# A change to a kernel

A Trainium2 kernel in Tile. Each change is traced through the code before it is run; then its result is given, and at the end why.

## The inputs

From the reference program:

~~~python
kernel_name = 'mk_decoder_preln_d2_seqx_r4_5f9f77'
~~~

The reference program's inputs, by name, type and shape:

~~~text
x: float32 [8, 112, 512]
ctx_2048: float32 [8, 375, 512]
mask_BxS2_ik0: int32 [8, 375]
mask_BxS2_bk0: bool [8, 375]
L0_attn_wq: float32 [512, 512]
L0_attn_bq: float32 [512]
L0_attn_wk: float32 [512, 512]
L0_attn_bk: float32 [512]
L0_attn_wv: float32 [512, 512]
L0_attn_bv: float32 [512]
L0_attn_wo: float32 [512, 512]
L0_attn_bo: float32 [512]
L0_xattn_Wq: float32 [512, 512]
L0_xattn_bq: float32 [512]
L0_xattn_Wk: float32 [512, 512]
L0_xattn_bk: float32 [512]
L0_xattn_Wv: float32 [512, 512]
L0_xattn_bv: float32 [512]
L0_xattn_Wo: float32 [512, 512]
L0_xattn_bo: float32 [512]
L0_xattn_ln_gamma: float32 [512]
L0_xattn_ln_beta: float32 [512]
L0_xattn_residual_scale: float32 []
L0_ffn_ln1_w: float32 [512]
L0_ffn_ln2_w: float32 [512]
L0_ffn_Wq: float32 [512, 4096]
L0_ffn_Wk: float32 [512, 512]
L0_ffn_Wv: float32 [512, 512]
L0_ffn_Wo: float32 [4096, 512]
L0_ffn_Wr: float32 [512, 32]
L0_ffn_expert_bias: float32 [32]
L0_ffn_Wg: float32 [32, 512, 256]
L0_ffn_Wu: float32 [32, 512, 256]
L0_ffn_Wd: float32 [32, 256, 512]
L0_ffn_Wsg: float32 [512, 256]
L0_ffn_Wsu: float32 [512, 256]
L0_ffn_Wsd: float32 [256, 512]
L1_attn_Wq: float32 [512, 512]
L1_attn_Wk: float32 [512, 512]
L1_attn_Wv: float32 [512, 512]
L1_attn_Wo: float32 [512, 512]
L1_attn_learnable_bias: float32 [32, 256]
L1_attn_softmax_offset: float32 [32]
L1_xattn_norm_w: float32 [512]
L1_xattn_wq: float32 [512, 512]
L1_xattn_wk: float32 [512, 512]
L1_xattn_wv: float32 [512, 512]
L1_xattn_wo: float32 [512, 512]
L1_xattn_wg: float32 [512, 512]
L1_ffn_w_gate: float32 [2048, 512]
L1_ffn_w_up: float32 [2048, 512]
L1_ffn_w_down: float32 [512, 2048]
~~~

## The kernel

This version passes the check below. Parts that the changes do not touch are left out, as marked.

~~~python
from contextlib import ExitStack, contextmanager
from functools import partial
from itertools import chain
import numpy as np
import concourse.bass as bass
import concourse.tile as tile
from concourse import mybir
from concourse._compat import with_exitstack
from concourse.masks import make_causal_mask, make_identity
FP = mybir.dt.float32
BF = mybir.dt.bfloat16
U8 = mybir.dt.uint8
# ... lines 13 to 17 left out
P = 128
B, S, D = 8, 112, 512
S2 = 375
NT = B * S
NTT = NT // P
HALF = NT // 2
HB = B // 2
KC = D // P
NKC = 3
KEYS = S2 // NKC
TAIL = 96
EARLY = S2 - TAIL
NEXP, NI, TOPK = 32, 256, 8
# ... lines 31 to 33 left out
NROWS = 4
SLOTS_MIN = 66
SLOTS = -(-NBLK // NWB) * NWB
# ... lines 37 to 40 left out
def decoder(ctx: ExitStack, tc: tile.TileContext, a, out: bass.AP):
# ... lines 42 to 58 left out
    V, A, G, T = (Engine(e) for e in (nc.vector, nc.scalar, nc.gpsimd, nc.tensor))
    @contextmanager
    def in_order():
        Engine.pinned = True
        yield
        Engine.pinned = False
# ... lines 65 to 68 left out
    sm = ctx.enter_context(tc.tile_pool(name="sm", bufs=3))
    rowp = ctx.enter_context(tc.tile_pool(name="rowp", bufs=3))
    work = [None]
    ps = ctx.enter_context(tc.tile_pool(name="ps", bufs=2, space=PSUM))
    @contextmanager
    def phase(name, waits="pool"):
        with tc.tile_pool(name=name, bufs=1, reuse_waits=waits) as stay, tc.tile_pool(
            name=f"{name}w", bufs=2, reuse_waits=waits
# ... lines 77 to 79 left out
    bank = [ps.tile([P, 512], FP, tag=f"bank{i}", name=f"bank{i}", bufs=1) for i in range(8)]
# ... lines 81 to 84 left out
    def mm_ps():
        return bank[turn("mm")]
    def sc_ps():
        return bank[2 + turn("sc")]
    def tp_ps():
        return bank[4 + turn("tp")]
    def o_ps():
        return bank[6:]
    def one_mm_ps():
        return bank[0]
    def sums_ps():
        return bank[1]
    four = bank[2:4] + bank[6:]
    def four_heads(lhs, rhs, m, n):
        for c in range(KC):
            for j in range(4):
                rows = slice(32 * j, 32 * j + 32)
                T.matmul(four[j][:m, c * n : (c + 1) * n], lhs(c)[rows], rhs(c)[rows],
                                 start=True, stop=True)
        return [bank[:m, : KC * n].rearrange("p (c k) -> p c k", c=KC) for bank in four]
# ... lines 105 to 117 left out
    bq0, bk0, bq1, bk1, ln1w, ln2w, normw = (cols[:, 4 * i : 4 * i + 4] for i in range(7))
    shape_consts = const.tile([P, 4 * S + P + 12], FP, tag="shape_consts", name="shape_consts")
    nc.sync.dma_start(shape_consts, a["shape_consts"])
    cos0, sin0, cos1, sin1 = (shape_consts[:, i * S : (i + 1) * S] for i in range(4))
    rot1 = shape_consts[:, 4 * S : 4 * S + P]
    mask4 = shape_consts[:, 4 * S + P : 4 * S + P + 4]
    mask8 = shape_consts[:, 4 * S + P + 4 : 4 * S + P + 12]
    ident = const.tile([P, P], FP, tag="ident", name="ident")
    make_identity(nc, ident)
    causal = const.tile([S, S], FP, tag="causal", name="causal")
    make_causal_mask(nc, causal, NEG)
    eps = {}
    for e in (1e-5, 1e-10, 1e-11):
# ... lines 131 to 160 stand in the diff
    def transpose_tile(hT, src, t, weight=None):
        tp = tp_ps()
        for c in range(KC):
            T.transpose(tp[:, c * P : (c + 1) * P], src[:, c * P : (c + 1) * P], ident)
        dst = hT[:, :, t * P : (t + 1) * P]
        tpv = tp.rearrange("p (c q) -> p c q", c=KC)
        if weight is None:
            A.copy(dst, tpv)
        else:
            V.tensor_tensor(dst, tpv, weight.unsqueeze(2).to_broadcast([P, KC, P]), ALU.mult)
    def normed_rows(bufs=3):
        return rowp.tile([P, D], FP, tag="xn", name="xn", bufs=bufs)
    def layernorm_T(hT, root=rsqrt):
        for t in range(NTT):
            mvr = row_scales(x[t], root)
            xn = normed_rows()
            normed(xn, x[t], mvr)
            transpose_tile(hT, xn, t)
    def new_hT():
        return act.tile([P, KC, NT], FP, tag="hT", name="hT")
    def matmul_k(dst, lhs, rhs, n=KC):
        for k in range(n):
            T.matmul(dst, lhs(k), rhs(k), start=(k == 0), stop=(k == n - 1))
    def project_T(hT, w, c, half):
        pp = mm_ps()
        matmul_k(
            pp[:, :HALF],
            lambda k: w[:, k, c * P : (c + 1) * P],
            lambda k: hT[:, k, half * HALF : (half + 1) * HALF],
        )
        return pp[:, :HALF]
    def project_T_all(dst, hT, w, bias=None):
        for half in range(2):
# ... lines 194 to 207 left out
    def value_tile(rows, nh, dh, tag, chunks=1):
# ... lines 209 to 215 left out
        tp = tp_ps()
        for j in range(4):
            T.transpose(tp[:S, j * S : (j + 1) * S], s[:, j, :], ident[:S, :S])
        pT = work[0].tile([S, 4, S], FP, tag=tag, name=tag, bufs=3)
# ... lines 220 to 243 left out
    def project_rows(hT, w, t, n=KC):
        pp = mm_ps()
        matmul_k(pp, lambda k: hT[:, k, t * P : (t + 1) * P], lambda k: w[:, k, :], n)
        return pp
    def self_values(hT, w, b, va, nh, dh, bias=None):
        pp = mm_ps()
        matmul_k(pp[:S, :], lambda k: hT[:, k, b * S : (b + 1) * S], lambda k: w[:, k, :])
        src = pp[:S, :].rearrange("p (h e) -> p h e", e=dh)
# ... lines 252 to 257 left out
    def normed_exps(scores, scale, less, n):
        probs = []
        for j, sc in enumerate(scores):
            s = work[0].tile([S, KC, n], FP, tag="st", name="st", bufs=9)
            V.scalar_tensor_tensor(s, sc, -scale, less(j), ALU.mult, ALU.subtract)
            probs.append(s)
        for s in probs:
            mx = sm.tile([S, 4], FP, tag="mx", name="mx")
            V.tensor_reduce(mx, s, AX.X, ALU.min)
            for c in range(KC):
                A.activation(s[:, c, :], s[:, c, :], AF.Exp, bias=mx[:, c : c + 1], scale=-1.0)
            den = sm.tile([S, 4], FP, tag="den4", name="den4")
            V.tensor_reduce(den, s, AX.X, ALU.add)
            rec = sm.tile([S, 4], FP, tag="rec4", name="rec4")
            V.reciprocal(rec, den)
            G.tensor_tensor(s, s, rec.unsqueeze(2).to_broadcast([S, 4, n]), ALU.mult)
        return probs
    def turned_probs(s, n):
        tp = tp_ps()
        for c in range(KC):
            T.transpose(tp[:n, c * S : (c + 1) * S], s[:, c, :], ident[:S, :S])
        pT = work[0].tile([n, KC, S], FP, tag="pTt", name="pTt", bufs=6)
        A.copy(pT, tp[:n, : 4 * S].rearrange("p (c q) -> p c q", c=KC))
        return pT
    def averages(oT, b, pTs, va, pv):
        for c in range(KC):
            for j in range(4):
                h = 4 * c + j
                T.matmul(
                    pv[32 * j : 32 * j + 32, c * S : (c + 1) * S],
# ... lines 288 to 293 stand in the diff
            bv = load_row(p0, a["a0_bv"], "bv")
            bo = load_row(p0, a["a0_bo"], "bo")
            hT = new_hT()
            layernorm_T(hT)
            for t in range(NTT):
                G.tensor_tensor(x[t], x[t], bo, ALU.add)
            qT = p0.tile([P, KC, NT], FP, tag="qT", name="qT")
            kT = p0.tile([P, KC, NT], FP, tag="kT", name="kT")
            oT = p0.tile([P, KC, NT], FP, tag="oT", name="oT")
            def project(half):
                for dst, w, bias in ((qT, wq, bq0), (kT, wk_, bk0)):
                    for c in range(KC):
                        pp = project_T(hT, w, c, half)
                        A.activation(dst[:, c, half * HALF : (half + 1) * HALF], pp, AF.Identity,
                                     bias=bias[:, c : c + 1])
                        yield
            def project_out():
                for t in range(NTT):
                    while finished[0] * S < (t + 1) * P:
                        yield
                    V.tensor_tensor(x[t], x[t], project_rows(oT, wo, t), ALU.add)
                    yield
            def values(b):
                va = work[0].tile([S, D], FP, tag="va", name="va")
                pp = mm_ps()
                matmul_k(pp[:S, :], lambda k: hT[:, k, b * S : (b + 1) * S], lambda k: wv[:, k, :])
                V.tensor_tensor(va, pp[:S, :], bv[:S, :], ALU.add)
                return va
# ... lines 322 to 325 left out
            beside = chain(project(1), project_out())
            finished = [0]
            waiting = None
            for b in range(B):
                tok = slice(b * S, (b + 1) * S)
                scores = four_heads(lambda c: qT[:, c, tok], lambda c: kT[:, c, tok], S, S)
                probs = normed_exps(scores, 32.0**-0.5, lambda j: causal4, S)
                va = values(b)
                next(beside)
                if waiting is not None:
                    averages_of(oT, *waiting)
                    finished[0] = b
                next(beside)
                waiting = b, va, probs
            averages_of(oT, *waiting)
# ... lines 341 to 346 left out
        kT = work[0].tile([P, KC, S2], FP, tag="kTx", name="kTx", bufs=1)
# ... lines 348 to 379 left out
    def any_early():
        with tc.tile_pool(name="early", bufs=1) as tmp:
# ... lines 382 to 392 left out
        rows = tmp.tile([KEYS, 1], FP, tag="emr", name="emr")
        V.tensor_reduce(rows, mf.rearrange("p b k -> p (b k)"), AX.X, ALU.add)
        one = tmp.tile([KEYS, 1], FP, tag="emo", name="emo")
        G.memset(one, 1.0)
        pp = sc_ps()
# ... lines 398 to 415 left out
        for half in range(2):
# ... lines 417 to 428 left out
    def l0_cross_attention(early, y):
        wq, wk_, wv, wo = (load_w(a[n], n) for n in ("c0_wq", "c0_wk", "c0_wv", "c0_wo"))
        with phase("c0") as p0:
            qT = p0.tile([P, KC, NT], FP, tag="qT", name="qT")
# ... lines 433 to 440 left out
            def mask_terms(src, rows, n, name):
                mi = p0.tile([rows, n], I32, tag=f"{name}i", name=f"{name}i")
                with nc.allow_non_contiguous_dma(reason="one word of each key"):
                    nc.sync.dma_start(mi, src)
                mf = p0.tile([rows, n], FP, tag=f"{name}f", name=f"{name}f")
                V.tensor_copy(mf, mi)
                V.tensor_scalar(mf, mf, 0.5, None, ALU.is_gt)
                mbias = p0.tile([rows, n], FP, tag=f"{name}b", name=f"{name}b")
                V.tensor_scalar(mbias, mf, -1.0, 50.0, ALU.add, ALU.mult)
                mscale = p0.tile([rows, n], FP, tag=f"{name}s", name=f"{name}s")
# ... lines 451 to 454 left out
            layernorm_T(hT, rsqrt_newton)
            for b in range(B):
                ce = work[0].tile([P, KC, EARLY], FP, tag="cTe", name="cTe", bufs=1)
                nc.sync.dma_start(ce, a["ctxT"][b][:, :, :EARLY])
                V.tensor_reduce(cTt[:, b, :, TAIL : TAIL + 1].rearrange("p c o -> p (c o)"), ce,
                                AX.X, ALU.add)
            for t in range(NTT):
                G.tensor_tensor(x[t], x[t], beta, ALU.add)
# ... lines 463 to 487 stand in the diff
                qbd = work[0].tile([P, KC, 4, S], FP, tag="kbd", name="qbd", bufs=1)
                for c in range(KC):
                    block_diagonal(qbd[:, c], qT[:, c, b * S : (b + 1) * S], mask4, 4)
                return qbd
            def outputs(po):
                den = sm.tile([S, 16], FP, tag="den", name="den")
                for d, src in zip(halves(den), sums_of(po, 32, 16)):
                    V.tensor_scalar_mul(d, src, 1.0 + 1e-8)
                rec = sm.tile([S, 16], FP, tag="rec", name="rec")
                V.reciprocal(rec, den)
                return normed_outputs(po, 32, 16, rec)
            def finish(b, po):
                turn_outputs(oT, b, outputs(po), tp_ps())
            def from_last_keys(stay):
                mbias, mscale = mask_terms(
                    a["c0_mask"].rearrange("p (b k) -> p b k", k=NKC)[KEYS - TAIL :, :, NKC - 1],
                    TAIL, B, "mt",
                )
                bvs = stay.tile([TAIL + 1, D], FP, tag="bvs", name="bvs")
# ... lines 507 to 509 left out
                G.memset(far[TAIL:, :], -50.0)
                kT = stay.tile([P, KC, B, TAIL], FP, tag="kTt", name="kTt")
                tail_keys(kT, cTt, wk_, bk1)
                pTs = [stay.tile([TAIL + 1, KC, S], FP, tag=f"pTt{i}", name=f"pTt{i}")
                       for i in range(8)]
                for pT in pTs:
                    A.activation(pT[TAIL:].rearrange("p c q -> p (c q)"), far[TAIL:, :], AF.Exp)
                vas = [stay.tile([TAIL + 1, 16, 33], FP, tag=f"vat{i}", name=f"vat{i}")
                       for i in range(2)]
                for va in vas:
                    G.memset(va[:TAIL, :, 32:33], 1.0)
                    G.memset(va[TAIL:, :, 32:33], float(EARLY))
                po = bank[:2]
                def values(b):
                    va = vas[b % 2]
                    pp = tp_ps()[: TAIL + 1, :]
                    matmul_k(pp, lambda k: cTt[:, b, k, :], lambda k: wv[:, k, :])
                    V.tensor_tensor(
                        va[:, :, :32], pp.rearrange("p (h e) -> p h e", e=32),
                        bvs.rearrange("p (h e) -> p h e", e=32), ALU.add,
                    )
                    return va
                def average(b, va):
                    for j in range(4):
                        pT = pTs[4 * (b % 2) + j]
                        for c in range(KC):
                            h = 4 * c + j
# ... lines 537 to 545 stand in the diff
                    for j, sc in enumerate(scores):
                        pT = pTs[4 * (b % 2) + j][:TAIL]
                        V.tensor_scalar(pT, sc, -lim, lim, ALU.max, ALU.min)
                        A.activation(pT, pT, AF.Exp, bias=mbias[:, b : b + 1],
                                     scale=mscale[:, b : b + 1])
# ... lines 551 to 567 stand in the diff
                for b in range(B):
                    kT, cT = context_keys(b, wk_, bk1)
                    qbd = queries_by_head(b)
                    va = context_values(cT, wv, bv)
                    po = o_ps()
                    pending = None
                    for c in range(KC):
                        pT = work[0].tile([KEYS, NKC, 4, S], FP, tag="pTx", name="pTx", bufs=1)
                        for kc in range(NKC):
                            i = b * NKC + kc
                            sc = sc_ps()
                            T.matmul(
                                sc[:KEYS, : 4 * S], kT[:, c, kc * KEYS : (kc + 1) * KEYS],
                                qbd[:, c].rearrange("p j q -> p (j q)"), start=True, stop=True,
                            )
                            e = pT[:, kc].rearrange("p j q -> p (j q)")
                            V.tensor_scalar(e, sc[:KEYS, : 4 * S], -lim, lim, ALU.max, ALU.min)
                            A.activation(e, e, AF.Exp, bias=mbias[:, i : i + 1],
                                         scale=mscale[:, i : i + 1])
                        if pending is not None:
                            context_average(po, *pending, va)
# ... lines 589 to 602 stand in the diff
        outer = work[0]
        with tc.If(n < 1) as no_early:
            with tc.tile_pool(name=f"{name}s", bufs=1) as stay, tc.tile_pool(name=f"{name}t", bufs=2) as w:
                work[0] = w
                last_keys(stay)
        with no_early.Else():
            with tc.tile_pool(name=f"{name}a", bufs=2) as w:
                work[0] = w
# ... lines 611 to 619 stand in the diff
        return xn
    def l0_block(yp, y, hT, late):
        weights = tc.dram_tile([NEXP * P, 3 * KC * NI], FP, name="weights")
        accs = [tc.dram_tile([NT + P, D], FP, name=f"acc{i}") for i in range(2)]
        constants = []
        l0_block_attention(y, hT, late, weights,
                           lambda: constants.extend(expert_constants(yp, accs)))
        l0_block_experts(yp, y, weights, accs, constants)
    def rope_halves(dst, pp):
        src = pp.rearrange("p (b q) -> p b q", q=S)
        d = dst.rearrange("p (b q) -> p b q", q=S)
        V.tensor_tensor(d, src, cos0.unsqueeze(1).to_broadcast([P, HB, S]), ALU.mult)
        qs = work[0].tile([P, HB, S], FP, tag="qs", name="qs")
        for lo, hi in ((0, 64), (64, 0)):
            V.tensor_tensor(
                qs[lo : lo + 64], src[hi : hi + 64],
                sin0[lo : lo + 64].unsqueeze(1).to_broadcast([64, HB, S]), ALU.mult,
            )
        G.tensor_tensor(d, d, qs, ALU.add)
    def l0_block_attention(y, hT, late, weights, prepare):
        wk_, wv = load_w(a["f0_wk"], "f0_wk"), load_w(a["f0_wv"], "f0_wv")
        with phase("f0", "tile") as p0:
            kT = p0.tile([P, 4, NT], FP, tag="kT", name="kT")
            def new_queries(hg):
                qT = p0.tile([P, 4, NT], FP, tag="qT", name="qT", bufs=2)
                return qT, load_w(a["f0_wq"][hg], "f0_wq")
            def project_queries(qT, wq, i):
                half, j = i // 4, i % 4
                rope_halves(qT[:, j, half * HALF : (half + 1) * HALF], project_T(hT, wq, j, half))
            qT, wq = new_queries(0)
# ... lines 650 to 662 left out
            def probabilities(hg, qT, b):
                sc = sc_ps()
                tok = slice(b * S, (b + 1) * S)
                for j in range(4):
                    T.matmul(
                        sc[:S, j * S : (j + 1) * S], qT[:, j, tok], kT[:, hg // 2, tok],
                        start=True, stop=True,
                    )
                s = work[0].tile([S, 4, S], FP, tag="s", name="s", bufs=4)
                V.scalar_tensor_tensor(
                    s, sc[:S, : 4 * S].rearrange("p (j q) -> p j q", j=4),
                    128.0**-0.5, causal4, ALU.mult, ALU.add,
                )
                mx = sm.tile([S, 4], FP, tag="mx", name="mx")
                V.tensor_reduce(mx, s, AX.X, ALU.max)
                softmax_exp(s, mx)
                den = sm.tile([S, 4], FP, tag="den", name="den")
                V.tensor_reduce(den, s, AX.X, ALU.add)
                rec = sm.tile([S, 4], FP, tag="rec", name="rec")
                V.reciprocal(rec, den)
                G.tensor_tensor(s, s, rec.unsqueeze(2).to_broadcast([S, 4, S]), ALU.mult)
                return s
            outs = o_ps()
            def average(hg, oT, b, s):
                pT = transpose_probs(s, "pT")
                po = outs[b % 2]
                kv = hg // 2
                T.matmul(
                    po[:, : 4 * S], v[:, b, kv * P : (kv + 1) * P],
                    pT.rearrange("p j q -> p (j q)"), start=True, stop=True,
                )
                A.copy(
                    oT[:, :, b * S : (b + 1) * S], po[:, : 4 * S].rearrange("p (j q) -> p j q", j=4)
                )
            def project_out(oT, wo, t):
                V.tensor_tensor(y[t], y[t], project_rows(oT, wo, t), ALU.add)
# ... lines 699 to 704 left out
            waiting, finished = [], []
            for hg in range(8):
                wo = load_w(a["f0_wo"][hg], "f0_wo")
                oT = p0.tile([P, 4, NT], FP, tag="oT", name="oT", bufs=2)
                if hg < 7:
                    qT_next, wq = new_queries(hg + 1)
                else:
                    prepare()
                for b in range(B):
                    waiting.append((hg, oT, b, probabilities(hg, qT, b)))
                    gather_weights(hg * B + b, waiting[-1][3])
                    if hg < 7:
                        project_queries(qT_next, wq, b)
                    if len(waiting) > 2:
                        average(*waiting.pop(0))
                    if b < NTT:
                        finished.append((oT, wo, b))
                    if len(finished) > LAG:
                        project_out(*finished.pop(0))
                qT = qT_next
            for one in waiting:
                average(*one)
            for one in finished:
                project_out(*one)
    def rmsnorm_rows_T(hT, rows, src, weight):
        for t in range(NTT):
# ... lines 731 to 737 stand in the diff
            transpose_tile(hT, xn, t, weight)
    def expert_constants(pool, accs):
        wr = pool.tile([P, KC, NEXP], FP, tag="wr", name="wr")
        nc.sync.dma_start(wr, a["e0_wr"])
        ebias = pool.tile([P, NEXP], FP, tag="ebias", name="ebias")
        nc.sync.dma_start(ebias, a["e0_bias"].partition_broadcast(P))
        wgus = wp.tile([P, 2, KC, NI], FP, tag="w", name="wgus")
        wds = wp.tile([P, 2, D], FP, tag="w", name="wds")
# ... lines 746 to 749 left out
        G.memset(zero, 0.0)
# ... lines 751 to 753 left out
    def l0_block_experts(yp, y, weights, accs, constants):
        with phase("e0") as p0:
            hrows = tc.dram_tile([NT, D + NEXP], FP, name="hrows")
            wr, ebias, wgus, wds = constants
            def counted(name, rows, n, base, step, mult, dtype=FP):
                c = p0.tile([rows, n], dtype, tag=name, name=name)
                G.iota(c, pattern=[[step, n]], base=base, channel_multiplier=mult,
# ... lines 761 to 776 left out
            before = p0.tile([P, P], BF, tag="before", name="before")
# ... lines 778 to 828 left out
            def fill(n):
                for _ in range(n):
                    next(shared, None)
# ... lines 832 to 872 left out
                end = sm.tile([NEXP, 1], FP, tag="end", name="end")
# ... lines 874 to 970 left out
                tok = p0.tile([P, SLOTS], FP, tag="tok", name="tok")
# ... lines 972 to 981 left out
                wbuf.append(act.tile([P, 3, KC * NI], FP, tag="hT", name="wbh"))
# ... lines 983 to 1062 left out
            odd = yp.tile([P, NTT, D], FP, tag="y", name="odd")
            for t in range(NTT):
                nc.sync.dma_start(odd[:, t, :], accs[1][t * P : (t + 1) * P, :])
                V.tensor_tensor(x[t], x[t], odd[:, t, :], ALU.add)
    def gated(dst, wg, wu, hT, halves=(0, 1)):
        for half in halves:
            tok = slice(half * HALF, (half + 1) * HALF)
            pg, pu = mm_ps(), sc_ps()
            matmul_k(pg[:, :HALF], lambda k: wg[:, k, :], lambda k: hT[:, k, tok])
            matmul_k(pu[:, :HALF], lambda k: wu[:, k, :], lambda k: hT[:, k, tok])
            sg = work[0].tile([P, HALF], FP, tag="sg", name="sg")
            A.activation(sg, pg[:, :HALF], AF.Silu)
            V.tensor_tensor(dst[:, tok], sg, pu[:, :HALF], ALU.mult)
    def l1_self_attention():
        wq, wk_, wv, wo = (load_w(a[n], n) for n in ("a1_wq", "a1_wk", "a1_wv", "a1_wo"))
        with phase("a1") as p0:
            flip = p0.tile([S, S], FP, tag="flip", name="flip")
            G.memset(flip, 0.0)
            G.affine_select(
                out=flip, in_=flip, compare_op=ALU.not_equal, fill=1.0, base=1 - S,
                pattern=[[1, S]], channel_multiplier=1,
            )
# ... lines 1085 to 1091 stand in the diff
                )
                pp = sc_ps()
                T.matmul(pp[:S, : 4 * S], flip, rows.rearrange("p h k -> p (h k)"),
                         start=True, stop=True)
                V.tensor_copy(
                    dist[:, 4 * i : 4 * i + 4, :].rearrange("p h k -> p (h k)"), pp[:S, : 4 * S]
                )
            off_in = p0.tile([S, 32], FP, tag="off_in", name="off_in")
            nc.sync.dma_start(off_in, a["a1_off"].partition_broadcast(S))
            off = p0.tile([S, 2, 4, KC], FP, tag="off", name="off")
            V.tensor_copy(off, off_in.rearrange("p (c j i) -> p i j c", c=KC, j=4))
            less_off = off_in.rearrange("p (i j c) -> p i j c", i=2, j=4)
            V.tensor_scalar_mul(less_off, off, -1.0)
            parity = p0.tile([P, 2], FP, tag="parity", name="parity")
            V.tensor_reduce(parity, mask8.rearrange("p (j i) -> p i j", i=2), AX.X, ALU.add)
            vas = [[p0.tile([S, 16, 2, 16], FP, tag=f"va{n}{i}", name=f"va{n}{i}")
                    for i in range(2)] for n in range(2)]
            for va in vas:
                for i in range(2):
                    G.memset(va[i][:, :, 1 - i, :], 0.0)
            hT = new_hT()
            layernorm_T(hT)
# ... lines 1114 to 1228 stand in the diff
            gate = [p0.tile([P, D], FP, tag=f"g{t}", name=f"g{t}") for t in range(NTT)]
            cTt = tail_contexts(p0)
            mask = p0.tile([S, B, S2], U8, tag="mask", name="mask")
            nc.sync.dma_start(
                mask.rearrange("p b k -> p (b k)"), a["c1_mask"].partition_broadcast(S)
# ... lines 1234 to 1246 stand in the diff
            qT = p0.tile([P, KC, NT], FP, tag="qT", name="qT")
            oT = p0.tile([P, KC, NT], FP, tag="oT", name="oT")
            project_T_all(qT, hT, wq)
            def mask_of(b, lo, tag):
                mbias = work[0].tile([S, S2 - lo], FP, tag=tag, name=tag, bufs=2 if lo else 1)
                V.tensor_copy(mbias, mask[:, b, lo:])
                some = sm.tile([S, 1], FP, tag="some", name="some")
# ... lines 1254 to 1256 left out
            def finish(b, po, some):
                rec = sm.tile([S, 16], FP, tag="rec", name="rec")
# ... lines 1259 to 1261 left out
                attention_out(oT, b, po, 32, 16, rec)
            def from_last_keys(stay):
                kT = stay.tile([P, KC, B, TAIL], FP, tag="kTt", name="kTt")
                tail_keys(kT, cTt, wk_, None)
                waiting = None
                for b in range(B):
                    mbias, some = mask_of(b, EARLY, "mbt")
                    scores = four_heads(lambda c: qT[:, c, b * S : (b + 1) * S],
                                        lambda c: kT[:, c, b, :], S, TAIL)
                    less = mbias.unsqueeze(1).to_broadcast([S, KC, TAIL])
                    probs = normed_exps(scores, 32.0**-0.5, lambda j: less, TAIL)
                    if waiting is not None:
                        average(*waiting)
# ... lines 1275 to 1278 left out
                    waiting = b, va, probs
                average(*waiting)
            def average(b, va, probs):
                averages(oT, b, [turned_probs(s, TAIL) for s in probs], va, sums_ps())
# ... lines 1283 to 1289 left out
                    def probabilities(c):
                        s = work[0].tile([S, 4, S2], FP, tag="sx", name="sx")
                        for j in range(4):
                            rows = slice(32 * j, 32 * j + 32)
                            sc = sc_ps()
                            T.matmul(
                                sc[:S, :S2], qT[rows, c, tok], kT[rows, c, :], start=True, stop=True
                            )
                            V.scalar_tensor_tensor(
                                s[:, j, :], sc[:S, :S2], 32.0**-0.5, mbias, ALU.mult, ALU.add
                            )
                        mx = sm.tile([S, 4], FP, tag="mx", name="mx")
                        V.tensor_reduce(mx, s, AX.X, ALU.max)
                        softmax_exp(s, mx)
                        return c, s
                    def average(c, s):
                        pT = work[0].tile([KEYS, NKC, 4, S], FP, tag="pTx", name="pTx")
                        for kc in range(NKC):
                            tp = tp_ps()
                            for j in range(4):
                                T.transpose(
                                    tp[:KEYS, j * S : (j + 1) * S],
                                    s[:, j, kc * KEYS : (kc + 1) * KEYS], ident[:S, :S],
                                )
                            A.copy(pT[:, kc], tp[:KEYS, : 4 * S].rearrange("p (j q) -> p j q", j=4))
                        context_average(po, c, pT, va)
# ... lines 1316 to 1346 left out
    with tc.tile_pool(name="y", bufs=1) as yp:
# ... lines 1348 to 1368 left out
    cos1, sin1 = np.tile(c, (16, 1)), np.tile(s, (16, 1))
# ... lines 1370 to 1396 left out
    for n, src in (("wq", "Wq"), ("wk", "Wk"), ("wv", "Wv"), ("wo", "Wo")):
# ... lines 1398 to 1410 left out
    for n, src in (("wg", "Wg"), ("wu", "Wu"), ("wd", "Wd")):
# ... lines 1412 to 1420 left out
    for n, src in (("wg", "w_gate"), ("wu", "w_up")):
# ... lines 1422 to 1439 left out
~~~

## The check

Each version is built for the chip and then run in the instruction-level simulator with its race detector on. The run must end, and the outputs must be finite and agree with the reference within bounds. A version can fail by a data race, a semaphore race, a deadlock, NaN or inf, wrong values, a read of memory that it has not written, or a refusal by the build. The simulator fills memory that was never written with NaN and refuses most reads of bytes that still belong to an earlier tile. Tile gives a tile its slot at its first write; tiles of one tag take their slots in the order in which the code first writes them, while other ready work may be reordered; a deadlock over slots is found when the kernel is built.

## Change 1, to the kernel above

~~~diff
--- before.py
+++ after.py
@@ -131,30 +131,33 @@
         eps[e] = const.tile([P, 1], FP, tag=f"eps{e}", name="eps")
         G.memset(eps[e], e)
     causal4 = causal.unsqueeze(1).to_broadcast([S, 4, S])
-    def rsqrt(dst, src, add, gain=1.0):
-        A.activation(dst, src, AF.Sqrt, bias=eps[add], scale=gain)
+    def rsqrt(dst, src, *terms):
+        for i, (gain, add) in enumerate(terms):
+            A.activation(dst[:, i : i + 1], src, AF.Sqrt, bias=eps[add], scale=gain)
         V.reciprocal(dst, dst)
-    def rsqrt_newton(dst, src, add, gain=1.0):
-        v = sm.tile([P, 1], FP, tag="nv", name="nv", bufs=4)
-        G.tensor_scalar(v, src, gain, add, ALU.mult, ALU.add)
+    ONCE = (1.0, 1e-5)
+    def twice(add):
+        return 1.0 + add, {1e-5: 1e-10, 1e-6: 1e-11}[add]
+    def rsqrt_newton(dst, src, *terms):
+        n = len(terms)
+        v = sm.tile([P, n], FP, tag=f"nv{n}", name="nv", bufs=4)
+        for i, (gain, add) in enumerate(terms):
+            G.tensor_scalar(v[:, i : i + 1], src, gain, add, ALU.mult, ALU.add)
         G.tensor_scalar(dst.bitcast(I32), v.bitcast(I32), -0.5, float(0x5F3759DF),
                         ALU.mult, ALU.add)
         for _ in range(3):
-            e = sm.tile([P, 1], FP, tag="ne", name="ne", bufs=4)
+            e = sm.tile([P, n], FP, tag=f"ne{n}", name="ne", bufs=4)
             G.tensor_tensor(e, dst, dst, ALU.mult)
             G.tensor_tensor(e, e, v, ALU.mult)
             G.tensor_scalar(e, e, -0.5, 1.5, ALU.mult, ALU.add)
             G.tensor_tensor(dst, dst, e, ALU.mult)
-    def row_scales(src, root=rsqrt):
+    def row_scales(src, root=rsqrt, terms=(ONCE,)):
         st = sm.tile([P, 6], FP, tag="bn", name="bn")
         V.bn_stats(st, src)
         mvr = sm.tile([P, 4], FP, tag="mvr", name="mvr", bufs=8)
         V.bn_aggr(mvr[:, :2], st)
-        root(mvr[:, 2:3], mvr[:, 1:2], 1e-5)
+        root(mvr[:, 2 : 2 + len(terms)], mvr[:, 1:2], *terms)
         return mvr
-    def twice_normed_scale(mvr, add, root=rsqrt):
-        root(mvr[:, 3:4], mvr[:, 1:2], {1e-5: 1e-10, 1e-6: 1e-11}[add], 1.0 + add)
-        return mvr[:, 3:4]
     def normed(dst, src, mvr, scale=None):
         V.tensor_scalar(dst, src, mvr[:, 0:1], mvr[:, 2:3] if scale is None else scale,
                         ALU.subtract, ALU.mult)
@@ -288,6 +291,12 @@
                     va[:, 32 * h : 32 * h + 32], pTs[j][:, c, :], start=True, stop=True,
                 )
         A.copy(oT[:, :, b * S : (b + 1) * S], pv[:, : KC * S].rearrange("p (c q) -> p c q", c=KC))
+    def all_of(pieces):
+        while True:
+            try:
+                next(pieces)
+            except StopIteration as end:
+                return end.value
     def l0_self_attention():
         wq, wk_, wv, wo = (load_w(a[n], n) for n in ("a0_wq", "a0_wk", "a0_wv", "a0_wo"))
         with phase("a0") as p0:
@@ -463,25 +472,21 @@
             oT = p0.tile([P, KC, NT], FP, tag="oT", name="oT")
             project_T_all(qT, hT, wq, bq1)
             hT = new_hT()
-            def project_out(t, pp, root):
+            def project_out(t, bank, root):
+                pp = bank()
                 matmul_k(pp, lambda k: oT[:, k, t * P : (t + 1) * P], lambda k: wo[:, k, :])
                 d = work[0].tile([P, D], FP, tag="d", name="d")
                 V.scalar_tensor_tensor(d, pp, rs, bo, ALU.mult, ALU.add)
                 mvr = row_scales(d, root)
+                yield
                 V.scalar_tensor_tensor(d, d, mvr[:, 0:1], gamma, ALU.subtract, ALU.mult)
                 V.scalar_tensor_tensor(x[t], d, mvr[:, 2:3], x[t], ALU.mult, ALU.add)
-            def finished_tiles():
-                rows = [None] * NTT
-                for t in range(LATE + 1):
-                    while finished[0] * S < (t + 1) * P and t < LATE:
-                        yield
-                    if t < LATE:
-                        project_out(t, tp_ps(), rsqrt_newton)
-                        rows[t] = block_norm(y, t, rsqrt_newton)
-                        yield
-                    if t > 0:
-                        transpose_tile(hT, rows[t - 1], t - 1, ln1w)
-                        yield
+                return (yield from block_norm(y, t, root))
+            def early_tile(t):
+                xn = yield from project_out(t, tp_ps, rsqrt_newton)
+                transpose_tile(hT, xn, t, ln1w)
+                yield
+            LATE = 4
             finished = [0]
             LATE = 5
             def queries_by_head(b):
@@ -537,9 +542,11 @@
                             T.matmul(po[h // 8][:S, h % 8 * 33 : h % 8 * 33 + 33], pT[:, c, :],
                                      va[:, h, :], start=True, stop=True)
                     return b, outputs(po)
-                beside = finished_tiles()
-                finished[0] = 0
                 waiting = turning = None
+                tiles = [early_tile(t) for t in range(LATE)]
+                def go_on(t):
+                    if 0 <= t < LATE:
+                        next(tiles[t], None)
                 for b in range(B):
                     scores = four_heads(lambda c: kT[:, c, b, :],
                                         lambda c: qT[:, c, b * S : (b + 1) * S], TAIL, S)
@@ -551,17 +558,16 @@
                     va = values(b)
                     if turning is not None:
                         turn_outputs(oT, *turning, tp_ps())
-                        finished[0] = b - 1
                         turning = None
-                    next(beside)
+                    go_on(b - 5)
+                    go_on(b - 4)
                     if waiting is not None:
                         turning = average(*waiting)
+                    go_on(b - 3)
                     waiting = b, va
-                    next(beside)
                 turn_outputs(oT, *turning, tp_ps())
                 turning = average(*waiting)
-                for _ in beside:
-                    pass
+                go_on(LATE - 1)
                 turn_outputs(oT, *turning, tp_ps())
             def from_all_keys():
                 mbias, mscale = mask_terms(a["c0_mask"], KEYS, B * NKC, "ma")
@@ -589,14 +595,11 @@
                         pending = c, pT
                     context_average(po, *pending, va)
                     finish(b, po)
-                finished[0] = B
-                for _ in finished_tiles():
-                    pass
+                for t in range(LATE):
+                    for _ in early_tile(t):
+                        pass
             by_early(early, "c0", from_last_keys, from_all_keys)
-            late = []
-            for t in range(LATE, NTT):
-                project_out(t, mm_ps(), rsqrt)
-                late.append((block_norm(y, t, rsqrt), t))
+            late = [(all_of(project_out(t, mm_ps, rsqrt)), t) for t in range(LATE, NTT)]
         return hT, late
     def by_early(early, name, last_keys, all_keys):
         n = nc.values_load(early[0:1, 0:1], min_val=0, max_val=B * S2)
@@ -611,9 +614,10 @@
                 all_keys()
         work[0] = outer
     def block_norm(y, t, root):
-        mvr = row_scales(x[t], root)
+        mvr = row_scales(x[t], root, (ONCE, twice(1e-5)))
+        yield
         xn = normed_rows()
-        normed(xn, x[t], mvr, twice_normed_scale(mvr, 1e-5, root))
+        normed(xn, x[t], mvr, mvr[:, 3:4])
         shift = sm.tile([P, 1], FP, tag="shift", name="shift", bufs=8)
         V.tensor_scalar(shift, mvr[:, 0:1], mvr[:, 2:3], -1.0, ALU.mult, ALU.mult)
         A.activation(y[t], x[t], AF.Identity, bias=shift, scale=mvr[:, 2:3])
@@ -731,7 +735,7 @@
             sq = sc_ps()
             c = sm.tile([P, 2], FP, tag="rms", name="rms", bufs=8)
             A.activation(sq, src[t], AF.Square, scale=D**-0.5, accum_out=c[:, 0:1])
-            rsqrt(c[:, 1:2], c[:, 0:1], 1e-5)
+            rsqrt(c[:, 1:2], c[:, 0:1], ONCE)
             xn = normed_rows()
             V.tensor_scalar_mul(xn, src[t], c[:, 1:2])
             nc.sync.dma_start(rows[t * P : (t + 1) * P, :D], xn)
@@ -1085,7 +1089,7 @@
             dist = p0.tile([S, 32, S], FP, tag="dist", name="dist")
             src = a["a1_bias"]
             for i in range(8):
-                rows = work[0].tile([S, 4, S], FP, tag="rows", name="rows")
+                rows = work[0].tile([P, 4, S], FP, tag="raw", name="rows")[:S]
                 nc.sync.dma_start(
                     rows, bass.AP(src.tensor, src.offset + 4 * i * (2 * S - 1),
                                   [[1, S], [2 * S - 1, 4], [1, S]])
@@ -1114,115 +1118,151 @@
             qT = p0.tile([P, KC, NT], FP, tag="qT", name="qT")
             kT = p0.tile([P, KC, NT], FP, tag="kT", name="kT")
             oT = p0.tile([P, KC, NT], FP, tag="oT", name="oT")
-            def project(half):
-                for dst, w in ((qT, wq), (kT, wk_)):
-                    for c in range(KC):
-                        raw = work[0].tile([P, HALF], FP, tag="raw", name="raw")
-                        A.copy(raw, project_T(hT, w, c, half))
-                        yield
-                        pr = mm_ps()
-                        T.matmul(pr[:, :HALF], rot1, raw, start=True, stop=True)
-                        qs = work[0].tile([P, HB, S], FP, tag="qs", name="qs")
-                        V.tensor_tensor(
-                            qs, pr[:, :HALF].rearrange("p (b q) -> p b q", q=S),
-                            sin1.unsqueeze(1).to_broadcast([P, HB, S]), ALU.mult,
-                        )
-                        qc = work[0].tile([P, HB, S], FP, tag="qc", name="qc")
-                        G.tensor_tensor(
-                            qc, raw.rearrange("p (b q) -> p b q", q=S),
-                            cos1.unsqueeze(1).to_broadcast([P, HB, S]), ALU.mult,
-                        )
-                        d = dst[:, c, half * HALF : (half + 1) * HALF]
-                        V.tensor_tensor(d.rearrange("p (b q) -> p b q", q=S), qc, qs, ALU.add)
-                        yield
-            def project_out():
-                for t in range(NTT):
-                    while finished[0] * S < (t + 1) * P:
-                        yield
-                    V.tensor_tensor(x[t], x[t], project_rows(oT, wo, t), ALU.add)
-                    yield
-            def values(b):
-                pp = mm_ps()
-                matmul_k(pp[:S, :], lambda k: hT[:, k, b * S : (b + 1) * S], lambda k: wv[:, k, :])
-                src = pp[:S, :].rearrange("p (h i e) -> p h i e", i=2, e=16)
-                for i in range(2):
-                    A.copy(vas[b % 2][i][:, :, i, :], src[:, :, i, :])
-            def probabilities(b, i):
-                tok = slice(b * S, (b + 1) * S)
-                q = work[0].tile([P, KC, S], FP, tag=f"q{i}", name=f"q{i}")
-                mask = parity[:, i : i + 1]
-                if i == 0:
-                    A.mul(q, qT[:, :, tok], mask)
-                else:
-                    G.tensor_scalar(q, qT[:, :, tok], mask, None, ALU.mult)
-                scores = four_heads(lambda c: q[:, c, :], lambda c: kT[:, c, tok], S, S)
+            def project(dst, w, c, half, bank=mm_ps):
+                raw = work[0].tile([P, HALF], FP, tag="raw", name="raw")
+                pp = bank()
+                matmul_k(pp[:, :HALF], lambda k: w[:, k, c * P : (c + 1) * P],
+                         lambda k: hT[:, k, half * HALF : (half + 1) * HALF])
+                yield
+                A.copy(raw, pp[:, :HALF])
+                yield
+                pr = bank()
+                T.matmul(pr[:, :HALF], rot1, raw, start=True, stop=True)
+                qc = work[0].tile([P, HB, S], FP, tag="qc", name="qc", bufs=1)
+                G.tensor_tensor(
+                    qc, raw.rearrange("p (b q) -> p b q", q=S),
+                    cos1.unsqueeze(1).to_broadcast([P, HB, S]), ALU.mult,
+                )
+                yield
+                qs = work[0].tile([P, HB, S], FP, tag="qs", name="qs", bufs=1)
+                V.tensor_tensor(
+                    qs, pr[:, :HALF].rearrange("p (b q) -> p b q", q=S),
+                    sin1.unsqueeze(1).to_broadcast([P, HB, S]), ALU.mult,
+                )
+                yield
+                d = dst[:, c, half * HALF : (half + 1) * HALF]
+                V.tensor_tensor(d.rearrange("p (b q) -> p b q", q=S), qc, qs, ALU.add)
+                yield
+            def project_out(t):
+                pp = one_mm_ps()
+                matmul_k(pp, lambda k: oT[:, k, t * P : (t + 1) * P], lambda k: wo[:, k, :])
+                yield
+                V.tensor_tensor(x[t], x[t], pp, ALU.add)
+                yield
+            STEPS = 2 * B
+            queries, scores, probs, minima, sinks, turned = {}, {}, {}, {}, {}, {}
+            def mask_queries(n):
+                b, i = divmod(n, 2)
+                queries[n] = work[0].tile([P, KC, S], FP, tag=f"q{i}", name=f"q{i}", bufs=1)
+                G.tensor_scalar(queries[n], qT[:, :, b * S : (b + 1) * S], parity[:, i : i + 1],
+                                None, ALU.mult)
+            def take_scores(n):
+                b, q = n // 2, queries.pop(n)
+                scores[n] = four_heads(lambda c: q[:, c, :],
+                                       lambda c: kT[:, c, b * S : (b + 1) * S], S, S)
+            def add_biases(n):
+                probs[n] = []
+                for j, sc in enumerate(scores.pop(n)):
+                    s = work[0].tile([S, KC, S], FP, tag="st", name="st", bufs=11)
+                    V.scalar_tensor_tensor(s, sc, -(16.0**-0.5), dist[:, 2 * j + n % 2 :: 8, :],
+                                           ALU.mult, ALU.subtract)
+                    probs[n].append(s)
+            def find_minima(n):
                 mn = sm.tile([S, 4, KC], FP, tag="mxs", name="mxs")
-                probs = []
-                for j, sc in enumerate(scores):
-                    s = work[0].tile([S, KC, S], FP, tag="st", name="st", bufs=9)
-                    V.scalar_tensor_tensor(s, sc, -(16.0**-0.5), dist[:, 2 * j + i :: 8, :],
-                                           ALU.mult, ALU.subtract)
-                    probs.append(s)
-                for j, s in enumerate(probs):
+                for j, s in enumerate(probs[n]):
                     V.tensor_reduce(mn[:, j, :], s, AX.X, ALU.min)
-                V.tensor_tensor(mn, mn, less_off[:, i], ALU.min)
-                sink = sm.tile([S, 4, KC], FP, tag="sink", name="sink")
-                V.tensor_tensor(sink, mn, off[:, i], ALU.add)
-                A.activation(sink, sink, AF.Exp)
+                V.tensor_tensor(mn, mn, less_off[:, n % 2], ALU.min)
+                sinks[n] = sm.tile([S, 4, KC], FP, tag="sink", name="sink")
+                V.tensor_tensor(sinks[n], mn, off[:, n % 2], ALU.add)
+                minima[n] = mn
+            def exps(n, j):
+                if j == 0:
+                    A.activation(sinks[n], sinks[n], AF.Exp)
+                s = probs[n][j]
+                for c in range(KC):
+                    A.activation(s[:, c, :], s[:, c, :], AF.Exp, bias=minima[n][:, j, c : c + 1],
+                                 scale=-1.0)
+            def divide(n):
                 den = sm.tile([S, 4, KC], FP, tag="den", name="den")
-                for j, s in enumerate(probs):
-                    for c in range(KC):
-                        A.activation(s[:, c, :], s[:, c, :], AF.Exp, bias=mn[:, j, c : c + 1],
-                                     scale=-1.0)
+                for j, s in enumerate(probs[n]):
                     V.tensor_reduce(den[:, j, :], s, AX.X, ALU.add)
-                V.tensor_tensor(den, den, sink, ALU.add)
+                V.tensor_tensor(den, den, sinks[n], ALU.add)
                 rec = sm.tile([S, 4, KC], FP, tag="rec", name="rec")
                 V.reciprocal(rec, den)
-                for j, s in enumerate(probs):
+                for j, s in enumerate(probs[n]):
                     G.tensor_tensor(s, s, rec[:, j, :].unsqueeze(2).to_broadcast([S, KC, S]),
                                     ALU.mult)
-                return probs
-            def turned_probs(s):
-                tp = tp_ps()
+            def turn_probs(n, j):
+                tp, s = tp_ps(), probs[n][j]
                 for c in range(KC):
                     T.transpose(tp[:S, c * S : (c + 1) * S], s[:, c, :], ident[:S, :S])
-                pT = work[0].tile([S, KC, S], FP, tag="pT", name="pT", bufs=10)
+                pT = work[0].tile([S, KC, S], FP, tag="pT", name="pT", bufs=12)
                 A.copy(pT, tp[:S, : 4 * S].rearrange("p (c q) -> p c q", c=KC))
-                return pT
-            def average(b, pTs):
-                pv = tp_ps()
+                turned.setdefault(n // 2, []).append(pT)
+            def values(b, h):
+                pp, ns = sums_ps(), slice(h * D // 2, (h + 1) * D // 2)
+                matmul_k(pp[:S, ns], lambda k: hT[:, k, b * S : (b + 1) * S],
+                         lambda k: wv[:, k, ns])
+                if h == 1:
+                    src = pp[:S, :].rearrange("p (h i e) -> p h i e", i=2, e=16)
+                    yield
+                    for i in range(2):
+                        A.copy(vas[b % 2][i][:, :, i, :], src[:, :, i, :])
+                yield
+            def average(b):
+                pTs, pv = turned.pop(b), tp_ps()
                 for c in range(KC):
                     for i in range(2):
                         for j in range(4):
                             va = vas[b % 2][i][:, 4 * c + j].rearrange("p i e -> p (i e)")
                             T.matmul(pv[32 * j : 32 * j + 32, c * S : (c + 1) * S], va,
-                                     pTs[i][j][:, c, :], start=(i == 0), stop=(i == 1))
+                                     pTs[4 * i + j][:, c, :], start=(i == 0), stop=(i == 1))
+                yield
                 A.copy(oT[:, :, b * S : (b + 1) * S],
                        pv[:, : KC * S].rearrange("p (c q) -> p c q", c=KC))
-            for _ in project(0):
+                yield
+            chunks = [(dst, w, c) for dst, w in ((qT, wq), (kT, wk_)) for c in range(KC)]
+            for one in chunks:
+                for _ in project(*one, 0):
+                    pass
+            for _ in project(*chunks[0], 1):
                 pass
-            beside = chain(project(1), project_out())
-            finished = [0]
-            def fill(n):
-                for _ in range(n):
-                    next(beside, None)
-            last = None
-            for b in range(B + 1):
-                now, pTs = [], []
-                for i in range(2):
-                    if b < B:
-                        now.append(probabilities(b, i))
-                    fill(1)
-                    if last is not None:
-                        pTs.append([turned_probs(s) for s in last[i]])
-                        if i == 1:
-                            average(b - 1, pTs)
-                            finished[0] = b
-                    fill(1)
-                if b < B:
-                    values(b)
-                last = now
-            fill(2 * NTT)
+            mask_queries(0)
+            with in_order():
+                beside = []
+                def advance():
+                    for one in list(beside):
+                        if next(one, "done") == "done":
+                            beside.remove(one)
+                for n in range(STEPS + 4):
+                    if n < STEPS:
+                        take_scores(n)
+                        add_biases(n)
+                    if n + 1 < STEPS:
+                        mask_queries(n + 1)
+                    b, odd = divmod(n - 4, 2)
+                    if 0 <= b < B and not odd:
+                        beside.append(average(b))
+                    if n < 7:
+                        beside.append(project(*chunks[n + 1], 1, one_mm_ps))
+                    for t in range(NTT):
+                        if odd and b >= 0 and (b + 1) * S >= (t + 1) * P > b * S:
+                            beside.append(project_out(t))
+                    if n < STEPS:
+                        beside.append(values(n // 2, n % 2))
+                    for j in range(4):
+                        if 0 <= n - 1 < STEPS:
+                            exps(n - 1, j)
+                        advance()
+                        if 0 <= n - 2 < STEPS:
+                            turn_probs(n - 2, j)
+                    if n < STEPS:
+                        find_minima(n)
+                    advance()
+                    if 0 <= n - 1 < STEPS:
+                        divide(n - 1)
+                while beside:
+                    advance()
     def l1_cross_attention(early):
         wg, wq, wk_, wv, wo = (load_w(a[n], n) for n in ("c1_wg", "c1_wq", "c1_wk", "c1_wv", "c1_wo"))
         with phase("c1") as p0:
@@ -1234,13 +1274,9 @@
             )
             hT = new_hT()
             for t in range(NTT):
-                st = sm.tile([P, 6], FP, tag="bn", name="bn")
-                V.bn_stats(st, x[t])
-                mvr = sm.tile([P, 4], FP, tag="mvr", name="mvr", bufs=8)
-                V.bn_aggr(mvr[:, :2], st)
-                scale = twice_normed_scale(mvr, 1e-6, rsqrt_newton)
+                mvr = row_scales(x[t], rsqrt_newton, (twice(1e-6),))
                 xn = normed_rows()
-                normed(xn, x[t], mvr, scale)
+                normed(xn, x[t], mvr)
                 transpose_tile(hT, xn, t, normw)
             for t in range(NTT):
                 A.activation(gate[t], project_rows(hT, wg, t), AF.Sigmoid)
~~~

### Trace

1. Diff inventory, in order.
 - Scales: `rsqrt`/`rsqrt_newton` take `*terms`; tags `nv{n}`, `ne{n}`; `row_scales` fills `mvr[:, 2:2+len(terms)]`.
 - `all_of` drains a generator and returns its value.
 - c0 `project_out` becomes a generator over `bank()`, with `early_tile(t)` added. `LATE = 4` is inserted above the kept lines `finished = [0]` and `LATE = 5`.
 - `from_last_keys`: `finished_tiles` is replaced by `tiles` and `go_on`. `from_all_keys` drains `early_tile(t)` fully. `late` uses `all_of`.
 - `block_norm` gains a `yield` and two terms.
 - The rms call passes `ONCE`. a1 `rows` moves to tag `raw` as `[P,4,S][:S]`.
 - a1 attention becomes a stepped loop in `in_order()`: banks 0, 1, four, tp; tags `st` 11, `pT` 12, `q0`/`q1`, `qc`, `qs` 1.
 - c1 uses `row_scales` with `twice(1e-6)`.

2. Scales. With two terms, `mvr[:, 2:4]` is `[P,2]`, and `v`, `e` are `[P,2]` as well. Each `v[:, i:i+1]` is written by its own `G.tensor_scalar` before the bitcast reads all of `v`. Column 2 holds the plain root and column 3 the doubled one, which is what `normed(xn, x[t], mvr, mvr[:, 3:4])` reads. On the `rsqrt` path the eps keys are 1e-5 and 1e-10, both in the `eps` loop. For c1, the single `twice(1e-6)` gives gain 1+1e-6 and add 1e-11 in column 2, which default `normed` reads. GpSimd touches SBUF only. Names and columns agree.

3. Value of `LATE`. The changed function executes `LATE = 4`, then `finished = [0]`, then `LATE = 5`. All are in the enclosing function, before `by_early(...)` calls either closure. So `tiles`, `go_on`, `from_all_keys` and `late` all see 5.

4. Segments of `early_tile(t)`. Segment 1: project, `d`, `row_scales(d)`, up to the yield in `project_out`. Segment 2: `x[t]` update and `row_scales(x[t], ...)` up to the yield in `block_norm`. Segment 3: `xn`, `shift`, the `y[t]` write, `transpose_tile(hT, xn, t, ln1w)`, up to the last yield. Three `next` calls are needed for each tile.

5. Calls by hand, B = 8. Per trip: `go_on(b - 5)`, `go_on(b - 4)`, later `go_on(b - 3)`.
 - b = 3: tile 0 segment 1.
 - b = 4: tile 0 segment 2, tile 1 segment 1.
 - b = 5: tile 0 segment 3, tile 1 segment 2, tile 2 segment 1.
 - b = 6: tile 1 segment 3, tile 2 segment 2, tile 3 segment 1.
 - b = 7: tile 2 segment 3, tile 3 segment 2, tile 4 segment 1.
 - After the loop: `go_on(LATE - 1)` is `go_on(4)`, tile 4 segment 2.
 With 4, the last call would have been tile 3 segment 3, which completes the set. With 5, tiles 3 and 4 both stop before segment 3.

6. Does any other line finish tiles 3 and 4? The old `for _ in beside: pass` is removed. `late` covers `range(5, 7)`, tiles 5 and 6 only. `from_all_keys` drains all five, but it is the `Else` branch. In the `n < 1` branch nothing writes `hT[:, :, 384:640]`, `y[3]` or `y[4]`. No close is found.

7. Are these read? `layout`: the new `hT` is returned and goes to `l0_block_attention`, where `project_T(hT, ..., half)` reads columns 0..447 and 448..895; both cover missing columns. `project_out` there reads `y[t]` in `V.tensor_tensor(y[t], y[t], ...)`. The hT tile comes from tag `hT` of `act`, which earlier layers used, and its slot is taken by the transposes of tiles 0 to 2. Columns 384..639 therefore still hold an earlier tile's bytes or bytes never written. The lines that transpose `late` are left out; `late` as built contains only t = 5 and 6.

8. Which branch runs? `n` counts early unmasked keys, and `tc.If(n < 1)` picks `from_last_keys`. The mask data is left out; the specialised branch and its far-key constant suggest it is the usual one. This is the main uncertainty, since the other branch would write all tiles.

9. Were the segments that do run early enough? Tile 4 segment 1 at b = 7 reads oT columns 512..639, batches 4 and 5. `turn_outputs` at b = 7 has stored batch 5. Tile 0 at b = 3 needs batches 0 and 1, and batch 1 is stored. That order holds.

10. a1 loop: `st`. Step n allocates 4 while n-1 and n-2 hold 8, total 12 against 11. The fourth `s` needs `turn_probs(n-2, 0)`, traced later in the same step. Could that transpose need a V operation behind the fourth `s`? Its inputs come from `divide(n-2)`, at the end of step n-1, and the PE work ahead of it writes bank 0 and bank 1, whose readers were traced in the previous step. No cycle appears at run time; how `Engine.pinned` treats the builder's order is in lines left out.

11. a1 loop: data. `project` for chunk 7 (kT, c = 3, half 1) starts at n = 6, with its sixth segment in the first `advance` of n = 7; `take_scores(8)` reads it at n = 8. `mask_queries(8)` at n = 7 reads only qT, finished at n = 3 (chunk 3 starts at n = 2). `vas[b % 2]` is rewritten at n = 2b+5, after `average(b)` issues at 2b+4, and Tile orders that write after the read. Bank 1: `values` halves use disjoint columns, and the second `start` clears bits, not data, as the Trainium skill's PSUM page states, so the finished first half stays.

12. Weighing. The unfinished tiles are certain on every schedule once the `n < 1` branch runs, and the first layer's block reads them before a1 is reached. Stale or unwritten bytes of `hT` are read by the f0 projections; a refusal of that read is expected before NaN could reach an output, with NaN the second possibility. The forecast is a read of memory that this tile never wrote.

Verdict before the run: it reads memory that it has not written, or goes out of bounds (chance of passing: 5 in 100).

### Result

The version read memory that it had not written, or went out of bounds.

~~~text
RuntimeError: Attempt to read data for sbuf tensor hT_1616 (id: 299) accessed memory that's potentially conflicting with
  - hT_1340 (line 183, id: 240)
~~~

## Trying a fix

Steps 3, 5 and 7 found this. The message reads `hT_1616` where bytes of `hT_1340`, the earlier tile, remain, as in columns 384 to 639. The kept `LATE = 5` must go, so that `go_on(LATE - 1)` finishes tile 3 and `late` covers 4 to 6.

~~~diff
--- before.py
+++ after.py
@@ -488,6 +488,4 @@
                 yield
             LATE = 4
-            finished = [0]
-            LATE = 5
             def queries_by_head(b):
                 qbd = work[0].tile([P, KC, 4, S], FP, tag="kbd", name="qbd", bufs=1)
~~~

Tile 3 now takes its segments at b = 6, at b = 7 and after the loop, and `late` returns tiles 4, 5 and 6, likely transposed in left-out lines. Those three rows fill the three `xn` slots exactly. The main risk is the a1 loop, whose run was hidden until now. No cycle shows in its traced order, so a pass is likelier than not. Chance of passing: 86 in 100.

The patched version passed the check.

The pass confirms that one tile count of 4 closes the fault and that the a1 loop, the stated risk, holds in the check; the patched version was not run on a chip. The patch cures: tile 3 gets its third call and tile 4 goes to `late`. It gives up only tile 4's place beside the attention loop, which `LATE = 4` intended. The transposes of `late` rest on left-out lines. The removed `finished = [0]` had no printed reader.

## Why change 1 failed

The deciding rule, from the check, is that the simulator refuses most reads of bytes still belonging to an earlier tile. Before the change `finished_tiles` and `late` shared one `LATE`, and `for _ in beside: pass` drained every early tile, so with `LATE = 5` no tile was left unfinished. By the code a chip would be harmed (not run): it would project stale `hT` columns, with those tiles' `y` writes missing too.

The trace in hindsight. Steps 3 to 6 decided it, and their call count recounts correctly.

Step 10 is false in "the PE work ahead of it writes bank 0 and bank 1": at even n from 4 to 16, `average` is the first to do work in `advance` and writes a bank from `tp_ps()`, and while n < 16 `take_scores(n)` writes the `four` banks. Its "whose readers were traced in the previous step" also fails at odd n from 3 to 15, where bank 1 was last read at n - 2; the argument needs only that the reader came earlier.

Step 11 is false in "its sixth segment in the first `advance` of n = 7" and "finished at n = 3". `project` has five working segments and each step makes five `advance` calls, so chunk 7 ends at n = 6 and chunk 3 at n = 2; the sixth call only returns.

Step 8 guessed the branch; the failed run indicates the `n < 1` one, since the other drains every early tile. The pass of the patched version agrees with steps 10 and 11 that the a1 loop is sound in the check.

To carry over. When a change turns straight work into generators stepped by hand, check that no later line reassigns the tile count, and count the `next` calls each tile gets in every branch against its segments.
